# A change to a kernel

A Trainium2 kernel in raw Bass. Each change is traced through the code before it is run; then its result is given, and at the end why.

## The inputs

The reference program's inputs, by name, type and shape:

~~~text
x: float32 [16, 128, 128]
fside_Bx1x1024x16_0: float32 [16, 1, 128, 16]
cond_1024: float32 [16, 128]
L0_cond_W: float32 [128, 128]
L0_cond_fc_bias: float32 [128]
L0_ffn_W1: float32 [512, 128]
L0_ffn_b1: float32 [512]
L0_ffn_W2: float32 [128, 512]
L0_ffn_b2: float32 [128]
L1_cond_Wxz: float32 [128, 128]
L1_cond_bxz: float32 [128]
L1_cond_Whz: float32 [128, 128]
L1_cond_bhz: float32 [128]
L1_cond_Wxr: float32 [128, 128]
L1_cond_bxr: float32 [128]
L1_cond_Whr: float32 [128, 128]
L1_cond_bhr: float32 [128]
L1_cond_Wxh: float32 [128, 128]
L1_cond_bxh: float32 [128]
L1_cond_Whh: float32 [128, 128]
L1_cond_bhh: float32 [128]
L1_cond_Whq: float32 [128, 128]
L1_cond_bhq: float32 [128]
L1_ffn_router_w: float32 [32, 128]
L1_ffn_router_b: float32 [32]
L1_ffn_weights1: float32 [32, 128, 32]
L1_ffn_bias1: float32 [32, 32]
L1_ffn_weights2: float32 [32, 32, 128]
L1_ffn_bias2: float32 [32, 128]
~~~

## The kernel

This version passes the check below. Parts that the changes do not touch are left out, as marked.

~~~python
from contextlib import ExitStack
import numpy as np
import concourse.bass as bass
from concourse import mybir
F32 = mybir.dt.float32
BF16 = mybir.dt.bfloat16
F16 = mybir.dt.float16
U32 = mybir.dt.uint32
ALU = mybir.AluOpType
ACT = mybir.ActivationFunctionType
AX = mybir.AxisListType
B, T, C = 16, 128, 128
R = 16
FF = 4 * C
NF = FF // C
E, HE = 32, 32
NE = E * HE // 128
STEPS = 16
K = T // STEPS
N = STEPS * B
EPS = 1e-5
EXPERT_STEPS = dict(logits=3, choice=4, penalties=5, turn=6, hidden=7)
LAST_STEPS = dict(logits=2, choice=3, penalties=3, turn=4, hidden=5)
LOW_RANK_SCALE = 1.0 / (C * R)
OFF = 1e30
V_FC, V_COND, V_B1, V_B2, V_BHQ, V_E1 = 0, 1, 1 + B, 1 + B + NF, 2 + B + NF, 3 + B + NF
NV = V_E1 + NE
WXR, WXZ, WXH, WHR, WHZ, WHH, WHQ = range(7)
GATES = 3
def cols(k, n=N):
    return slice(k * n, (k + 1) * n) if isinstance(k, int) else bass.ds(k * n, n)
def build(nc, xT, vT, early, vectors, ffn, gru, gate_bias, consts, expand, router,
          w1, w2, bias1, bias2, outT):
    ctx = ExitStack()
    with ctx:
        def sb(name, shape, dt=F32):
            return ctx.enter_context(nc.sbuf_tensor(name, shape, dt))
        def bank(name):
            return ctx.enter_context(nc.psum_tensor(name, [128, 512], F32))
        def sem(name):
            return ctx.enter_context(nc.semaphore(name))
        x_sb = sb("x_sb", [128, B, T])
        v_sb = sb("v_sb", [R, B, C])
        wt_sb = sb("wt_sb", [128, C])
        vec = sb("vec", [128, NV])
        ffn_sb = sb("ffn_sb", [128, 2, FF])
        gru_sb = sb("gru_sb", [128, 7, C])
        gb_sb = sb("gb_sb", [3, 2, GATES, C])
        const_sb = sb("const_sb", [128, 128 + 96 + 3])
        expand_sb = sb("expand_sb", [E, NE * 128])
        router_sb = sb("router_sb", [128, 2, E])
        b1_sb = sb("b1_sb", [1, NE * 128])
        w1_sb = sb("w1_sb", [128, NE * 128])
        w2_sb = sb("w2_sb", [128, NE, C])
        b2_sb = sb("b2_sb", [96, C])
        weff = sb("weff", [128, B, C])
        seq_bias = sb("seq_bias", [128, B])
        pre = sb("pre", [128, 2, 4, T])
        g = sb("g", [128, T * B])
        g_hi = sb("g_hi", [128, T * B], F16)
# ... lines 61 to 66 left out
        nthr = sb("nthr", [128, 2])
        below = sb("below", [128, 2, FF], F16)
        wq16 = sb("wq16", [128, 2, FF], F16)
        wq = sb("wq", [128, 2, FF])
# ... lines 71 to 104 left out
        pen = sb("pen", [128, 2, 96], BF16)
        penT = sb("penT", [E, N], BF16)
        maskT = sb("maskT", [96, N], BF16)
        res = sb("res", [128, 2, N])
        y_last = sb("y_last", [128, 2, 128])
        y_last_hi = sb("y_last_hi", [128, 2, 128], F16)
        y_last_lo = sb("y_last_lo", [128, 2, 128], F16)
        lg_last = sb("lg_last", [128, 2, E])
        top_last = sb("top_last", [128, 2, 8])
        idx_last = sb("idx_last", [128, 2, 8], U32)
        pen_last = sb("pen_last", [128, 2, 96], BF16)
        penT_last = sb("penT_last", [E + 3, 2, 128], BF16)
        maskT_last = sb("maskT_last", [96, 2, 128], BF16)
        hid_last_hi = sb("hid_last_hi", [128, 2, NE, 128], F16)
        hid_last_lo = sb("hid_last_lo", [128, 2, NE, 128], F16)
        r_sb = sb("r_sb", [128, 2, B])
        z_sb = sb("z_sb", [128, 2, B])
        cand = sb("cand", [128, 2, B])
        keep = sb("keep", [128, 2, B])
        rh = sb("rh", [128, 2, B])
        zh = sb("zh", [128, 2, B])
        m = sb("m", [128, 2, B])
        rh_p = sb("rh_p", [128, 2, 2, B], F16)
        zh_p = sb("zh_p", [128, 2, 2, B], F16)
        m_p = sb("m_p", [128, 2, 2, B], F16)
        R_bank = [bank("R0"), bank("R1")]
        ZH_bank = [bank("ZH0"), bank("ZH1")]
        F_bank = [bank("F0"), bank("F1")]
        O_bank = bank("O")
        L_bank = bank("L")
        vv_bank = [F_bank[0], F_bank[1], R_bank[0], R_bank[1]]
        pre_bank = [ZH_bank[0], ZH_bank[1], O_bank, L_bank]
        maskT_ps = L_bank[:, 320:320 + N // 2].bitcast(BF16)
        last_hid_bank = [R_bank[0], ZH_bank[0], F_bank[0], F_bank[1]]
        last_out_bank = [R_bank[1], ZH_bank[1]]
        x_in = [sem(f"x_in{i}") for i in range(4)]
        v_in, early_in, vec_in, ffn_in, gru_in = (sem(n) for n in
            ("v_in", "early_in", "vec_in", "ffn_in", "gru_in"))
        gb_in, const_in, expand_in, router_in, w1_in, w2_in, b2_in = (sem(n) for n in
            ("gb_in", "const_in", "expand_in", "router_in", "w1_in", "w2_in", "b2_in"))
        ones_set = sem("ones_set")
        vv_mm, weff_made, pre_mm, pre_made, g_made = (sem(n) for n in
            ("vv_mm", "weff_made", "pre_mm", "pre_made", "g_made"))
        bias_made, asum_made, gamma_mm, thr_step, below_made, wq_made = (sem(n) for n in
            ("bias_made", "asum_made", "gamma_mm", "thr_step", "below_made", "wq_made"))
        gb_step, b2_step, ident_made, expand_made = (sem(n) for n in
            ("gb_step", "b2_step", "ident_made", "expand_made"))
        ffn_hid_mm, ffn_relu, ffn_out_mm, x1_made = (sem(n) for n in
            ("ffn_hid_mm", "ffn_relu", "ffn_out_mm", "x1_made"))
        proj_mm = sem("proj_mm")
        whq_mm, y2_made, logit_mm, logits_made, top_made, idx_made, pen_made = (sem(n) for n in
            ("whq_mm", "y2_made", "logit_mm", "logits_made", "top_made", "idx_made", "pen_made"))
        turn_mm, masks_made, exp_hid_mm, exp_relu, exp_out_mm, res_made, out_sent = (sem(n) for n in
            ("turn_mm", "masks_made", "exp_hid_mm", "exp_relu", "exp_out_mm", "res_made", "out_sent"))
        r_mm, z_mm, cand_mm = sem("r_mm"), sem("z_mm"), sem("cand_mm")
        r_made, z_made, cand_made = sem("r_made"), sem("z_made"), sem("cand_made")
        keep_made, h_made = sem("keep_made"), sem("h_made")
        rh_full, zh_full, m_full = sem("rh_full"), sem("zh_full"), sem("m_full")
        rh_hi, zh_hi, m_hi = sem("rh_hi"), sem("zh_hi"), sem("m_hi")
        rh_lo, zh_lo, m_lo = sem("rh_lo"), sem("zh_lo"), sem("m_lo")
        gru_hi_made, gru_lo_made = sem("gru_hi_made"), sem("gru_lo_made")
        wq16_made, ffn0_out = sem("wq16_made"), sem("ffn0_out")
        w1_hi_made, w2_hi_made, router_hi_made, w_lo_made = (sem(n) for n in
# ... lines 168 to 178 left out
        def hist_col(par, t):
            if t < 0:
                par, t = 1 - par, STEPS - 1
            return hist[:, par, t * B:(t + 1) * B]
        @block.sync
        def _(sp):
            sp.dma_start(v_sb[:], vT).then_inc(v_in, 16)
            for i in range(4):
                sp.dma_start(x_sb[:, 4 * i:4 * i + 4, :], xT[:, 4 * i:4 * i + 4, :]).then_inc(x_in[i], 16)
            sp.dma_start(router_sb[:], router).then_inc(router_in, 16)
            sp.dma_start(w2_sb[:], w2).then_inc(w2_in, 16)
            sp.dma_start(b2_sb[:], bias2).then_inc(b2_in, 16)
            sp.dma_start(b1_sb[:], bias1).then_inc(b1_in, 16)
            def store(f, par):
                sp.wait_ge(res_made, f + 1)
                sp.dma_start(outT[:, cols(f)], res[:, par, :]).then_inc(out_sent, 16)
                sp.wait_ge(out_sent, 16 * f + 16)
# ... lines 196 to 207 left out
        def _(pool):
# ... lines 209 to 212 left out
            def g_low(n):
                pool.wait_ge(g_hi_made, n)
                nc.gpsimd.tensor_tensor(g_lo[:, cols(n)], g[:, cols(n)], g_hi[:, cols(n)],
                                        ALU.subtract).then_inc(g_lo_made, 1)
            def x1_low(n):
                pool.wait_ge(x1_hi_made, n)
                nc.gpsimd.tensor_tensor(x1_lo[:], x1[:, cols(n)], x1_hi[:], ALU.subtract).then_inc(x1_lo_made, 1)
            def ffn_low(n, j):
                pool.wait_ge(ffn_hi, (n - 1) * NF + j + 1)
                nc.gpsimd.tensor_tensor(hid_lo[:, j, :], hid[:, j % 2, :], hid_hi[:, j, :],
                                        ALU.subtract).then_inc(ffn_lo, 1)
            def y_low(q):
                pool.wait_ge(y_hi_made, q + 1)
                nc.gpsimd.tensor_tensor(y_lo[:], y_sb[:], y_hi[:], ALU.subtract).then_inc(y_lo_made, 1)
            def expert_low(q, c):
                pool.wait_ge(exp_hi, q * NE + c + 1)
                nc.gpsimd.tensor_tensor(hid_lo[:, c % 4, :], hid[:, c % 2, :], hid_hi[:, c % 4, :],
                                        ALU.subtract).then_inc(exp_lo, 1)
# ... lines 231 to 251 left out
            g_low(1)
            def chunk(k, first, experts, ffn, more_g):
                if ffn:
                    ffn_low(k + 1, 0)
# ... lines 256 to 258 left out
                if ffn:
                    for j in range(2, NF):
                        ffn_low(k + 1, j)
                    x1_low(k + 1)
                if more_g and first:
                    g_low(k + 2)
                if first:
                    for hi_made, full, hi, lo in ((w1_hi_made, w1_sb[:], w1_hi[:], w1_lo[:]),
                                                  (w2_hi_made, w2_sb[:], w2_hi[:], w2_lo[:]),
# ... lines 268 to 280 left out
        def _(act):
# ... lines 282 to 284 left out
            act.dma_start(gru_sb[:], gru).then_inc(gru_in, 16)
            act.dma_start(expand_sb[:], expand).then_inc(expand_in, 16)
            act.dma_start(w1_sb[:], w1).then_inc(w1_in, 16)
            def ffn_hidden_relu(n, j):
                act.wait_ge(ffn_hid_mm, n * NF + j + 1)
                if j >= 2:
                    if isinstance(n, int) and n == 0:
                        act.wait_ge(ffn0_out, j - 1)
                    else:
                        act.wait_ge(ffn_lo, (n - 1) * NF + j - 1)
                nc.scalar.activation(hid[:, j % 2, :], F_bank[j % 2][:, 0:N], ACT.Relu,
                                     bias=vec[:, V_B1 + j:V_B1 + j + 1]).then_inc(ffn_relu, 1)
            def y_evacuate(q):
                act.wait_ge(whq_mm, q + 1)
                nc.scalar.activation(y_sb[:], L_bank[:, 0:N], ACT.Identity,
                                     bias=vec[:, V_BHQ:V_BHQ + 1]).then_inc(y2_made, 1)
            def expert_relu(q, c):
                act.wait_ge(exp_hid_mm, q * NE + c + 1)
                if c >= 2:
                    act.wait_ge(exp_lo, q * NE + c - 1)
                nc.scalar.activation(hid[:, c % 2, :], F_bank[c % 2][:, 0:N], ACT.Relu,
                                     bias=vec[:, V_E1 + c:V_E1 + c + 1]).then_inc(exp_relu, 1)
            def last_y_evacuate(h):
                act.wait_ge(last_y_mm, h + 1)
                nc.scalar.activation(y_last[:, h, :], L_bank[:, 0:128], ACT.Identity,
                                     bias=vec[:, V_BHQ:V_BHQ + 1]).then_inc(last_y, 1)
            def last_relu(h, c):
                act.wait_ge(last_hid_mm, h * NE + c + 2)
                nc.scalar.activation(hid_last_hi[:, h, c:c + 2, :],
                                     last_hid_bank[c // 2][:, 0:256].rearrange("p (c n) -> p c n", c=2),
                                     ACT.Relu).then_inc(last_hi, 1)
            for i in range(4):
                act.wait_ge(pre_made, i + 1)
                nc.scalar.activation(g[:].rearrange("p (t b) -> p b t", b=B)[:, 4 * i:4 * i + 4, :],
                                     pre[:, i % 2, :, :], ACT.Gelu).then_inc(g_made, 1)
            for j in range(NF):
                ffn_hidden_relu(0, j)
            def gru_chunk(k, par, experts, ffn, last=False):
                at = LAST_STEPS if last else EXPERT_STEPS
                for t in range(STEPS):
                    p = t % 2
                    act.wait_ge(r_mm, k * STEPS + t + 1)
                    nc.scalar.activation(r_sb[:, p, :], R_bank[par][:, t * B:(t + 1) * B],
                                         ACT.Sigmoid).then_inc(r_made, 1)
                    act.wait_ge(z_mm, k * STEPS + t + 1)
                    nc.scalar.activation(z_sb[:, p, :], ZH_bank[par][:, t * B:(t + 1) * B],
                                         ACT.Sigmoid).then_inc(z_made, 1)
                    if experts and t == 1:
                        y_evacuate(k - 1)
                    if last and t == 9:
                        last_y_evacuate(0)
                    act.wait_ge(cand_mm, k * STEPS + t + 1)
                    nc.scalar.activation(cand[:, p, :], ZH_bank[par][:, N + t * B:N + (t + 1) * B],
                                         ACT.Tanh).then_inc(cand_made, 1)
                    if ffn and t < NF:
                        ffn_hidden_relu(k + 1, t)
                    if experts and at["hidden"] <= t < at["hidden"] + NE:
                        expert_relu(k - 1, t - at["hidden"])
                    if last and 13 <= t:
                        last_relu(0, 2 * (t - 13))
            gru_chunk(0, 0, False, True)
            for k in range(1, K - 1):
                gru_chunk(k, k % 2, True, True)
            gru_chunk(K - 1, (K - 1) % 2, True, False, last=True)
            last_y_evacuate(1)
            last_relu(0, 6)
# ... lines 351 to 353 left out
        def _(dve):
            def x1_evacuate(n):
                if isinstance(n, int) and n == 0:
                    dve.wait_ge(ffn0_out, NF)
                else:
                    dve.wait_ge(ffn_out_mm, n)
                nc.vector.scalar_tensor_tensor(
                    out=x1[:, cols(n)].rearrange("p (t b) -> p t b", b=B),
                    in0=O_bank[:, 0:N].rearrange("p (t b) -> p t b", b=B),
                    scalar=vec[:, V_B2:V_B2 + 1],
                    in1=x_sb[:, :, cols(n, STEPS)].rearrange("p b t -> p t b"),
                    op0=ALU.add, op1=ALU.add).then_inc(x1_made, 1)
            def logits(q):
                dve.wait_ge(logit_mm, q + 1)
                nc.vector.tensor_tensor(
                    lg[:], L_bank[:, N:N + 2 * E].rearrange("p (i e) -> p i e", i=2),
                    router_sb[:, 1:2, :].broadcast_to([128, 2, E]), ALU.add).then_inc(logits_made, 1)
            def best_logit(q):
                dve.wait_ge(logits_made, q + 1)
                for i in range(2):
                    nc.vector.max(top[:, i, :], lg[:, i, :]).then_inc(top_made, 1)
            def best_expert(q):
                dve.wait_ge(top_made, 2 * q + 2)
                for i in range(2):
                    nc.vector.max_index(idx[:, i, :], top[:, i, :], lg[:, i, :]).then_inc(idx_made, 1)
            def penalties(q):
                dve.wait_ge(idx_made, 2 * q + 2)
                for i in range(2):
                    nc.vector.tensor_scalar(pen[:, i, :], const_sb[:, 128:224], idx[:, i, 0:1], 1.0,
                                            ALU.is_equal, ALU.subtract).then_inc(pen_made, 1)
            def masks(q):
                dve.wait_ge(turn_mm, q + 1)
                nc.vector.tensor_copy(penT[:], maskT_ps[0:E, :]).then_inc(masks_made, 1)
                nc.vector.tensor_scalar(maskT[:], maskT_ps[0:96, :], 1.0, None, ALU.add).then_inc(masks_made, 1)
            def finish(f, par):
                dve.wait_ge(exp_out_mm, f * NE + NE)
                if not isinstance(f, int) or f >= 2:
                    dve.wait_ge(out_sent, f * 16 - 16)
                nc.vector.scalar_tensor_tensor(out=res[:, par, :], in0=O_bank[:, 0:N], scalar=0.0,
                                               in1=x1[:, cols(f)], op0=ALU.max,
                                               op1=ALU.add).then_inc(res_made, 1)
            def g_high(n):
                nc.vector.tensor_copy(g_hi[:, cols(n)], g[:, cols(n)]).then_inc(g_hi_made, 1)
            def x1_high(n):
                dve.wait_ge(x1_made, n + 1)
                nc.vector.tensor_copy(x1_hi[:], x1[:, cols(n)]).then_inc(x1_hi_made, 1)
            def ffn_high(n, j):
                dve.wait_ge(ffn_relu, n * NF + j + 1)
                nc.vector.tensor_copy(hid_hi[:, j, :], hid[:, j % 2, :]).then_inc(ffn_hi, 1)
            def y_high(q):
                dve.wait_ge(y2_made, q + 1)
                nc.vector.tensor_copy(y_hi[:], y_sb[:]).then_inc(y_hi_made, 1)
            def expert_high(q, c):
                dve.wait_ge(exp_relu, q * NE + c + 1)
                if c >= 4:
                    dve.wait_ge(exp_out_mm, q * NE + c - 3)
                nc.vector.tensor_copy(hid_hi[:, c % 4, :], hid[:, c % 2, :]).then_inc(exp_hi, 1)
            def last_y_parts(h):
                dve.wait_ge(last_y, h + 1)
                nc.vector.tensor_copy(y_last_hi[:, h, :], y_last[:, h, :]).then_inc(last_y_hi, 1)
                dve.wait_ge(last_y_hi, h + 1)
                nc.vector.tensor_tensor(y_last_lo[:, h, :], y_last[:, h, :], y_last_hi[:, h, :],
                                        ALU.subtract).then_inc(last_y_lo, 1)
            def last_best_logit(h):
                dve.wait_ge(last_logit_mm, h + 1)
                nc.vector.tensor_tensor(lg_last[:, h, :], L_bank[:, N:N + E], router_sb[:, 1, :],
                                        ALU.add).then_inc(last_logits, 1)
                dve.wait_ge(last_logits, h + 1)
                nc.vector.max(top_last[:, h, :], lg_last[:, h, :]).then_inc(last_top, 1)
            def last_best_expert(h):
                dve.wait_ge(last_top, h + 1)
                nc.vector.max_index(idx_last[:, h, :], top_last[:, h, :], lg_last[:, h, :]).then_inc(last_idx, 1)
            def last_penalties(h):
                dve.wait_ge(last_idx, h + 1)
                nc.vector.tensor_scalar(pen_last[:, h, :], const_sb[:, 128:224], idx_last[:, h, 0:1], 1.0,
                                        ALU.is_equal, ALU.subtract).then_inc(last_pen, 1)
            def make_last_masks(h):
                dve.wait_ge(last_turn_mm, h + 1)
                nc.vector.tensor_copy(penT_last[0:E, h, :], maskT_ps[0:E, 0:128]).then_inc(last_masks, 1)
                nc.vector.tensor_scalar(maskT_last[:, h, :], maskT_ps[0:96, 0:128], 1.0, None,
                                        ALU.add).then_inc(last_masks, 1)
            def last_low(h, c):
                dve.wait_ge(last_hi, (h * NE + c) // 2 + 1)
                nc.vector.scalar_tensor_tensor(
                    out=hid_last_lo[:, h, c:c + 2, :],
                    in0=last_hid_bank[c // 2][:, 0:256].rearrange("p (c n) -> p c n", c=2), scalar=0.0,
                    in1=hid_last_hi[:, h, c:c + 2, :], op0=ALU.max, op1=ALU.subtract).then_inc(last_lo, 1)
            def last_finish(h):
                dve.wait_ge(last_out_mm, h + 1)
                if h == 0:
                    dve.wait_ge(out_sent, (K - 1) * 16 - 16)
                half = slice(h * 128, (h + 1) * 128)
                nc.vector.scalar_tensor_tensor(
                    out=res[:, (K - 1) % 2, half], in0=last_out_bank[h][:, 0:128], scalar=0.0,
                    in1=x1[:, (K - 1) * N + h * 128:(K - 1) * N + (h + 1) * 128],
                    op0=ALU.max, op1=ALU.add).then_inc(last_res, 1)
            dve.wait_ge(vec_in, 16)
            nc.vector.tensor_scalar(seq_bias[:], vec[:, V_COND:V_COND + B], vec[:, V_FC:V_FC + 1], None,
                                    ALU.add).then_inc(bias_made, 1)
            h0 = vec[:, V_COND:V_COND + B]
            nc.vector.tensor_copy(hist[:, 1, (STEPS - 1) * B:N], h0).then_inc(h_made, 1)
            nc.vector.tensor_copy(m_p[:, 0, 0, :], h0).then_inc(m_hi, 1)
            dve.wait_ge(m_hi, 1)
            nc.vector.tensor_tensor(m_p[:, 0, 1, :], h0, m_p[:, 0, 0, :], ALU.subtract).then_inc(m_lo, 1)
            def effective_weights(i):
                dve.wait_ge(vv_mm, i + 1)
                nc.vector.scalar_tensor_tensor(
                    out=weff[:, 4 * i:4 * i + 4, :],
                    in0=vv_bank[i][:].rearrange("p (b c) -> p b c", b=4), scalar=LOW_RANK_SCALE,
                    in1=wt_sb[:].rearrange("p (o c) -> p o c", o=1).broadcast_to([128, 4, C]),
                    op0=ALU.mult, op1=ALU.add).then_inc(weff_made, 1)
            def pre_activations(i):
                dve.wait_ge(pre_mm, i + 1)
                if i >= 2:
                    dve.wait_ge(g_made, i - 1)
                nc.vector.tensor_tensor(
                    pre[:, i % 2, :, :], pre_bank[i][:].rearrange("p (b t) -> p b t", b=4),
                    seq_bias[:, 4 * i:4 * i + 4].rearrange("p (b o) -> p b o", o=1).broadcast_to([128, 4, T]),
                    ALU.add).then_inc(pre_made, 1)
            def below_threshold(w):
                nc.vector.tensor_scalar(below[:, w, :], ffn_sb[:, w, :], nthr[:, w:w + 1], None,
                                        ALU.is_lt).then_inc(below_made, 1)
            def ternary(w):
                dve.wait_ge(below_made, w + 1)
                nc.vector.scalar_tensor_tensor(out=wq[:, w, :], in0=ffn_sb[:, w, :], scalar=thr[:, w:w + 1],
                                               in1=below[:, w, :], op0=ALU.is_gt,
                                               op1=ALU.subtract).then_inc(wq_made, 1)
            dve.wait_ge(early_in, 16)
            effective_weights(0)
            effective_weights(1)
            dve.wait_ge(ffn_in, 16)
            nc.vector.tensor_reduce(asum[:], ffn_sb[:], AX.X, ALU.add,
                                    apply_absolute_value=True).then_inc(asum_made, 1)
            effective_weights(2)
            dve.wait_ge(gamma_mm, 1)
            nc.vector.tensor_scalar(gam[:], F_bank[0][:, 0:2], 1.0 / (FF * C), EPS,
                                    ALU.mult, ALU.add).then_inc(thr_step, 1)
            dve.wait_ge(thr_step, 1)
            nc.vector.tensor_scalar(thr[:], gam[:], 0.5, None, ALU.mult).then_inc(thr_step, 1)
            nc.vector.tensor_scalar(nthr[:], gam[:], -0.5, None, ALU.mult).then_inc(thr_step, 1)
            dve.wait_ge(thr_step, 3)
            dve.wait_ge(bias_made, 1)
            pre_activations(0)
            below_threshold(0)
            effective_weights(3)
            below_threshold(1)
            pre_activations(1)
            ternary(0)
            pre_activations(2)
            ternary(1)
            pre_activations(3)
            dve.wait_ge(wq_made, 2)
            nc.vector.tensor_copy(wq16[:], wq[:]).then_inc(wq16_made, 1)
            dve.wait_ge(gru_in, 16)
            nc.vector.tensor_copy(gru_hi[:], gru_sb[:, 0:WHQ, :]).then_inc(gru_hi_made, 1)
            dve.wait_ge(gru_hi_made, 1)
            nc.vector.tensor_tensor(gru_lo[:], gru_sb[:, 0:WHQ, :], gru_hi[:], ALU.subtract).then_inc(gru_lo_made, 1)
            dve.wait_ge(g_made, 4)
            g_high(1)
            x1_evacuate(0)
            def router_constants(t):
                if t == 1:
                    nc.vector.tensor_copy(ident[:], const_sb[:, 0:128]).then_inc(ident_made, 1)
                if t == 2:
                    dve.wait_ge(expand_in, 16)
                    nc.vector.tensor_scalar(expand_off[0:E, :], expand_sb[:], OFF, None, ALU.mult).then_inc(expand_made, 1)
                if t in (3, 5):
                    dve.wait_ge(w1_in, 16)
                    half = slice((t // 4) * 512, (t // 4 + 1) * 512)
                    nc.vector.tensor_copy(w1_hi[:, half], w1_sb[:, half]).then_inc(w1_hi_made, 1)
                if t in (8, 9):
                    dve.wait_ge(w2_in, 16)
                    half = slice((t - 8) * NE // 2, (t - 7) * NE // 2)
                    nc.vector.tensor_copy(w2_hi[:, half, :], w2_sb[:, half, :]).then_inc(w2_hi_made, 1)
                if t == 12:
                    nc.vector.memset(penT_last[E:E + 3, :, :], 1.0).then_inc(b1_ones, 1)
                if t == 6:
                    nc.vector.tensor_copy(router_hi[:], router_sb[:, 0, :]).then_inc(router_hi_made, 1)
                    dve.wait_ge(b2_in, 16)
                    nc.vector.tensor_copy(b2part[:, 0, :], b2_sb[:]).then_inc(b2_step, 1)
                if t == 7:
                    dve.wait_ge(b2_step, 1)
                    nc.vector.tensor_tensor(b2res[:, 0, :], b2_sb[:], b2part[:, 0, :], ALU.subtract).then_inc(b2_step, 1)
                if t == 10:
                    dve.wait_ge(b2_step, 2)
                    nc.vector.tensor_copy(b2part[:, 1, :], b2res[:, 0, :]).then_inc(b2_step, 1)
                if t == 11:
                    dve.wait_ge(b2_step, 3)
                    nc.vector.tensor_tensor(b2res[:, 1, :], b2res[:, 0, :], b2part[:, 1, :], ALU.subtract).then_inc(b2_step, 1)
                if t == 13:
                    dve.wait_ge(b2_step, 4)
                    nc.vector.tensor_copy(b2part[:, 2, :], b2res[:, 1, :]).then_inc(b2_step, 1)
                if t == 14:
                    dve.wait_ge(b2_step, 5)
                    for i in range(3):
                        rows = slice(32 * i, 32 * i + 32)
                        nc.vector.tensor_copy(bias2_3[rows, :], b2part[rows, i, :]).then_inc(b2_step, 1)
            def bias1_parts(quarter, i):
# ... lines 552 to 557 left out
                if i == 0:
                    ins = nc.vector.tensor_copy(parts[:, 0, :], b1_sb[:, at])
                if i == 1:
                    ins = nc.vector.tensor_tensor(rest[:, 0, :], b1_sb[:, at], parts[:, 0, :], ALU.subtract)
                if i == 2:
                    ins = nc.vector.tensor_copy(parts[:, 1, :], rest[:, 0, :])
                if i == 3:
                    ins = nc.vector.tensor_tensor(rest[:, 1, :], rest[:, 0, :], parts[:, 1, :], ALU.subtract)
                if i == 4:
                    ins = nc.vector.tensor_copy(parts[:, 2, :], rest[:, 1, :])
                ins.then_inc(b1_step, 1)
            def gru_chunk(k, par, first, experts, ffn, fin, more_g, last=False):
                at = LAST_STEPS if last else EXPERT_STEPS
                for t in range(STEPS):
# ... lines 572 to 590 left out
                    dve.wait_ge(cand_made, step + 1)
                    nc.vector.tensor_tensor(m_p[:, q, 0, :], keep[:, p, :], cand[:, p, :], ALU.mult).then_inc(m_hi, 1)
                    nc.vector.tensor_tensor(m[:, q, :], keep[:, p, :], cand[:, p, :], ALU.mult).then_inc(m_full, 1)
                    dve.wait_ge(m_full, step + 1)
                    nc.vector.tensor_tensor(m_p[:, q, 1, :], m[:, q, :], m_p[:, q, 0, :],
                                            ALU.subtract).then_inc(m_lo, 1)
                    nc.vector.tensor_tensor(h_new, zh[:, q, :], m[:, q, :], ALU.add).then_inc(h_made, 1)
                    if first:
                        router_constants(t)
                    if fin and t == 0:
                        finish(k - 2, par)
                    if experts and t == at["logits"]:
                        logits(k - 1)
# ... lines 604 to 615 left out
                            best_expert(k - 1)
                        if t == at["penalties"]:
                            penalties(k - 1)
                        if t == at["turn"]:
                            masks(k - 1)
                        if at["hidden"] <= t < at["hidden"] + NE:
                            expert_high(k - 1, t - at["hidden"])
                    if ffn and t == 4:
                        x1_evacuate(k + 1)
                    if more_g and t == 9:
                        g_high(k + 2)
                    if 1 <= k <= NE * 128 // N and 10 <= t < 15:
                        bias1_parts(k - 1, t - 10)
                    if last and t == 9:
                        last_y_parts(0)
                    if last and t == 10:
                        last_best_logit(0)
                    if last and t == 11:
                        last_best_expert(0)
                        last_penalties(0)
                    if last and 13 <= t < 15:
                        last_low(0, 2 * (t - 13))
            dve.wait_ge(router_in, 16)
            gru_chunk(0, 0, True, False, True, False, True)
            gru_chunk(1, 1, False, True, True, False, True)
            for k in range(2, K - 1):
                gru_chunk(k, k % 2, False, True, True, True, k + 2 < K)
            gru_chunk(K - 1, (K - 1) % 2, False, True, False, True, False, last=True)
            last_low(0, 4)
            last_y_parts(1)
            last_low(0, 6)
            finish(K - 2, K % 2)
            last_best_logit(1)
            last_best_expert(1)
            last_penalties(1)
            make_last_masks(1)
            last_finish(0)
            for c in range(0, NE, 2):
                last_low(1, c)
            last_finish(1)
        @block.tensor
        def _(pe):
            mm = nc.tensor.matmul
            def three(out, w_hi, w_lo, a_hi, a_lo, stop, wait_lo=None, start=False):
                mm(out, w_lo, a_hi, start=start, stop=False)
                mm(out, w_hi, a_hi, start=False, stop=False)
                if wait_lo:
                    pe.wait_ge(*wait_lo)
                return mm(out, w_hi, a_lo, start=False, stop=stop)
            def ffn_hidden(n, j):
                if j == 0:
                    pe.wait_ge(g_hi_made, n)
                    pe.wait_ge(g_lo_made, n)
                if j >= 2:
                    pe.wait_ge(ffn_relu, n * NF + j - 1)
                w = wq16[:, 0, j * 128:(j + 1) * 128]
                mm(F_bank[j % 2][:, 0:N], w, g_hi[:, cols(n)], start=True, stop=False)
                mm(F_bank[j % 2][:, 0:N], w, g_lo[:, cols(n)], start=False, stop=True).then_inc(ffn_hid_mm, 1)
            def ffn_out(n, j):
                w = wq16[:, 1, j * 128:(j + 1) * 128]
                pe.wait_ge(ffn_hi, (n - 1) * NF + j + 1)
                mm(O_bank[:, 0:N], w, hid_hi[:, j, :], start=(j == 0), stop=False)
                pe.wait_ge(ffn_lo, (n - 1) * NF + j + 1)
                i = mm(O_bank[:, 0:N], w, hid_lo[:, j, :], start=False, stop=(j == NF - 1))
                if j == NF - 1:
                    i.then_inc(ffn_out_mm, 1)
            def projection(par, gate):
                return [R_bank[par][:, 0:N], ZH_bank[par][:, 0:N], ZH_bank[par][:, N:2 * N]][gate]
            def project_bias(par, gate):
                mm(projection(par, gate), gbias3[:, gate * C:(gate + 1) * C], ones3[:], start=(gate < 2), stop=False,
                   skip_group_check=True)
            def project_first(gate):
                mm(projection(0, gate), gru_sb[:, WXR + gate, :], x1[:, cols(0)], start=False, stop=False,
                   skip_group_check=True)
            def project_high(n, par, gate):
                if gate == 0:
                    pe.wait_ge(x1_hi_made, n)
                mm(projection(par, gate), gru_lo[:, WXR + gate, :], x1_hi[:], start=False, stop=False,
                   skip_group_check=True)
                mm(projection(par, gate), gru_hi[:, WXR + gate, :], x1_hi[:], start=False, stop=False,
                   skip_group_check=True)
            def project_low(n, par, gate):
                if gate == 0:
                    pe.wait_ge(x1_lo_made, n)
                mm(projection(par, gate), gru_hi[:, WXR + gate, :], x1_lo[:], start=False, stop=False,
                   skip_group_check=True)
            def whq(q, par, half):
                at = slice(half * (N // 2), (half + 1) * (N // 2))
                i = mm(L_bank[:, at], gru_sb[:, WHQ, :], hist[:, par, at], start=True, stop=True)
                if half == 1:
                    i.then_inc(whq_mm, 1)
            def router_logits(q):
                pe.wait_ge(y_lo_made, q + 1)
                for i in range(2):
                    out, tok = L_bank[:, N + i * E:N + (i + 1) * E], slice(i * 128, (i + 1) * 128)
                    mm(out, y_lo[:, tok], router_hi[:], start=True, stop=False)
                    mm(out, y_hi[:, tok], router_hi[:], start=False, stop=False)
                    ins = mm(out, y_hi[:, tok], router_lo[:], start=False, stop=True)
                ins.then_inc(logit_mm, 1)
            def turn_masks(q):
                pe.wait_ge(pen_made, 2 * q + 2)
                for i in range(2):
                    ins = nc.tensor.transpose(maskT_ps[0:96, i * 128:(i + 1) * 128], pen[:, i, :], ident[:])
                ins.then_inc(turn_mm, 1)
            def expert_hidden(q, c):
                if c >= 2:
                    pe.wait_ge(exp_relu, q * NE + c - 1)
                block_c = slice(c * 128, (c + 1) * 128)
                three(F_bank[c % 2][:, 0:N], w1_hi[:, block_c], w1_lo[:, block_c], y_hi[:], y_lo[:], False, start=True)
                if c == 0:
                    pe.wait_ge(masks_made, 2 * q + 1)
                mm(F_bank[c % 2][:, 0:N], expand_off[0:E, block_c], penT[:], start=False,
                   stop=True).then_inc(exp_hid_mm, 1)
            def expert_bias2(q):
                pe.wait_ge(masks_made, 2 * q + 2)
                mm(O_bank[:, 0:N], bias2_3[:], maskT[:], start=True, stop=False)
            def expert_out(q, c):
                pe.wait_ge(exp_hi, q * NE + c + 1)
                three(O_bank[:, 0:N], w2_hi[:, c, :], w2_lo[:, c, :], hid_hi[:, c % 4, :], hid_lo[:, c % 4, :],
                      c == NE - 1, (exp_lo, q * NE + c + 1)).then_inc(exp_out_mm, 1)
            def last_whq(h):
                mm(L_bank[:, 0:128], gru_sb[:, WHQ, :], hist[:, (K - 1) % 2, h * 128:(h + 1) * 128],
                   start=True, stop=True).then_inc(last_y_mm, 1)
            def last_router_logits(h):
                pe.wait_ge(last_y_lo, h + 1)
                out = L_bank[:, N:N + E]
                mm(out, y_last_lo[:, h, :], router_hi[:], start=True, stop=False)
                mm(out, y_last_hi[:, h, :], router_hi[:], start=False, stop=False)
                mm(out, y_last_hi[:, h, :], router_lo[:], start=False, stop=True).then_inc(last_logit_mm, 1)
            def last_turn_masks(h):
                pe.wait_ge(last_pen, h + 1)
                nc.tensor.transpose(maskT_ps[0:96, 0:128], pen_last[:, h, :], ident[:]).then_inc(last_turn_mm, 1)
            def last_hidden(h, c):
                if c == 0:
                    pe.wait_ge(last_masks, 2 * h + 2)
                if h == 1 and c % 2 == 0:
                    pe.wait_ge(last_lo, c // 2 + 1)
                out = last_hid_bank[c // 2][:, (c % 2) * 128:(c % 2 + 1) * 128]
                block_c = slice(c * 128, (c + 1) * 128)
                mm(out, expand_off[:, block_c], penT_last[:, h, :], start=True, stop=False)
                three(out, w1_hi[:, block_c], w1_lo[:, block_c], y_last_hi[:, h, :], y_last_lo[:, h, :],
                      True).then_inc(last_hid_mm, 1)
            def last_out(h, c):
                out = last_out_bank[h][:, 0:128]
                if c == 0:
                    mm(out, bias2_3[:], maskT_last[:, h, :], start=True, stop=False)
                if c % 2 == 0:
                    pe.wait_ge(last_lo, (h * NE + c) // 2 + 1)
                ins = three(out, w2_hi[:, c, :], w2_lo[:, c, :], hid_last_hi[:, h, c, :],
                            hid_last_lo[:, h, c, :], c == NE - 1)
                if c == NE - 1:
                    ins.then_inc(last_out_mm, 1)
            def product(out, gate, part, low=False):
                if not low:
                    mm(out, gru_lo[:, WHR + gate, :], part, start=False, stop=False, skip_group_check=True)
                return mm(out, gru_hi[:, WHR + gate, :], part, start=False, stop=low, skip_group_check=True)
            def low_rank(i):
                for b in range(4 * i, 4 * i + 4):
                    ins = mm(vv_bank[i][:, (b % 4) * C:(b % 4 + 1) * C], v_sb[:, b, :], v_sb[:, b, :],
                             start=True, stop=True)
                ins.then_inc(vv_mm, 1)
            def pre_product(i):
                pe.wait_ge(weff_made, i + 1)
                pe.wait_ge(x_in[i], 16)
                for b in range(4 * i, 4 * i + 4):
                    ins = mm(pre_bank[i][:, (b % 4) * T:(b % 4 + 1) * T], weff[:, b, :], x_sb[:, b, :],
                             start=True, stop=True)
                ins.then_inc(pre_mm, 1)
            pe.wait_ge(v_in, 16)
            low_rank(0)
            low_rank(1)
            pre_product(0)
            low_rank(2)
            pe.wait_ge(asum_made, 1)
            pe.wait_ge(ones_set, 2)
            mm(F_bank[0][:, 0:2], ones[:], asum[:], start=True, stop=True).then_inc(gamma_mm, 1)
            pre_product(1)
            low_rank(3)
            pre_product(2)
            pre_product(3)
            pe.wait_ge(g_made, 4)
            pe.wait_ge(wq_made, 2)
            def first_hidden(j):
                if j >= 2:
                    pe.wait_ge(ffn_relu, j - 1)
                mm(F_bank[j % 2][:, 0:N], wq[:, 0, j * 128:(j + 1) * 128], g[:, cols(0)],
                   start=True, stop=True).then_inc(ffn_hid_mm, 1)
            def first_out(j):
                pe.wait_ge(ffn_relu, j + 1)
                mm(O_bank[:, 0:N], wq[:, 1, j * 128:(j + 1) * 128], hid[:, j % 2, :],
                   start=(j == 0), stop=(j == NF - 1)).then_inc(ffn0_out, 1)
            first_hidden(0)
            first_hidden(1)
            for j in range(NF):
                first_out(j)
                if j + 2 < NF:
                    first_hidden(j + 2)
            pe.wait_ge(gru_in, 16)
            pe.wait_ge(gb_step, 10)
            pe.wait_ge(x1_made, 1)
            for gate in range(GATES):
                project_bias(0, gate)
                project_first(gate)
            pe.wait_ge(gru_lo_made, 1)
            pe.wait_ge(wq16_made, 1)
            def gru_chunk(k, par, first, experts, ffn, fin, last=False):
                when = LAST_STEPS if last else EXPERT_STEPS
                for t in range(STEPS):
                    q = t % 2
                    step = k * STEPS + t
                    at = slice(t * B, (t + 1) * B)
                    r_out, z_out = R_bank[par][:, at], ZH_bank[par][:, at]
                    if not (first and t == 0):
                        pe.wait_ge(zh_lo, step)
                        product(r_out, 0, zh_p[:, q, 0, :])
                        product(r_out, 0, zh_p[:, q, 1, :], low=True)
                    pe.wait_ge(m_hi, step + 1)
                    product(r_out, 0, m_p[:, q, 0, :])
                    if not (first and t == 0):
                        product(z_out, 1, zh_p[:, q, 0, :])
                        product(z_out, 1, zh_p[:, q, 1, :], low=True)
                    product(z_out, 1, m_p[:, q, 0, :])
                    pe.wait_ge(m_lo, step + 1)
                    product(r_out, 0, m_p[:, q, 1, :], low=True).then_inc(r_mm, 1)
                    product(z_out, 1, m_p[:, q, 1, :], low=True).then_inc(z_mm, 1)
                    if ffn and t < NF:
                        ffn_hidden(k + 1, t)
                    if experts and t == 0:
                        whq(k - 1, 1 - par, 0)
                    if experts and not last and t == when["logits"]:
                        router_logits(k - 1)
                    if ffn and t == 4:
                        for gate in range(GATES):
                            project_bias(1 - par, gate)
                    if ffn and t == 6:
                        project_high(k + 1, 1 - par, 0)
                    if experts and t == when["turn"]:
                        turn_masks(k - 1)
                    if experts and when["hidden"] <= t < when["hidden"] + NE:
                        expert_hidden(k - 1, t - when["hidden"])
                    if ffn and t == 15:
                        project_high(k + 1, 1 - par, 2)
                        project_low(k + 1, 1 - par, 2)
                    if last and t == 10:
                        last_router_logits(0)
                    if last and 13 <= t:
                        last_hidden(0, 2 * (t - 13))
                        last_hidden(0, 2 * (t - 13) + 1)
                    pe.wait_ge(z_made, step + 1)
                    pe.wait_ge(rh_hi, step + 1)
                    c_out = ZH_bank[par][:, N + t * B:N + (t + 1) * B]
                    product(c_out, 2, rh_p[:, q, 0, :])
                    pe.wait_ge(rh_lo, step + 1)
                    product(c_out, 2, rh_p[:, q, 1, :], low=True).then_inc(cand_mm, 1)
                    if experts and t == 0:
                        whq(k - 1, 1 - par, 1)
                    if fin and t == 1:
# ... lines 873 to 917 left out
def kernel(x, fside_Bx1x1024x16_0, cond_1024, L0_cond_W, L0_cond_fc_bias, L0_ffn_W1, L0_ffn_b1,
# ... lines 919 to 928 left out
    arrays = {
# ... lines 930 to 938 left out
        "consts": np.concatenate([np.eye(128, dtype=f32), np.tile(np.arange(E, dtype=f32), (128, 3)),
# ... lines 940 to 949 left out
    args = [nc.dram_tensor(n, v.shape, mybir.dt.from_np(v.dtype), kind="ExternalInput").ap()
            for n, v in arrays.items()]
    out = nc.dram_tensor("outT", (C, T * B), F32, kind="ExternalOutput").ap()
# ... lines 953 to 956 left out
~~~

## The check

Each version is built for the chip and then run in the instruction-level simulator with its race detector on. The run must end, and the outputs must be finite and agree with the reference within bounds. A version can fail by a data race, a semaphore race, a deadlock, NaN or inf, wrong values, a read of memory that it has not written, or a refusal by the build. The simulator fills memory that was never written with NaN and refuses most reads of bytes that still belong to an earlier tile. The race detector takes semaphore waits and drains, with what follows from them, as order. Queue order serves between TensorE's matmuls and transposes, except in the row-tile case below; on another engine it does not order a compute instruction's write after an earlier compute instruction's read, whatever the distance. It also counts as data races, when nothing orders them, two engines on one PSUM bank and 32-partition quadrant, reads included; two matmuls from different row tiles of one tiling mode into one bank and quadrant; and two Pool instructions in which different Q7 cores both read or both write the same 16 partitions, the cores being counted from each operand's start partition. A wait on an engine's compute instruction covers its earlier compute instructions. Most reads of SBUF or PSUM bytes last written under another tensor's name are refused, padding included.

## Change 1, to the kernel above

~~~diff
--- before.py
+++ after.py
@@ -21,7 +21,9 @@
 EPS = 1e-5
 EXPERT_STEPS = dict(logits=3, choice=4, penalties=5, turn=6, hidden=7)
 LAST_STEPS = dict(logits=2, choice=3, penalties=3, turn=4, hidden=5)
+PRE_GROUPS = [range(0, 4), range(4, 8), range(8, 12), range(12, 14), range(14, 16)]
 LOW_RANK_SCALE = 1.0 / (C * R)
+KEEP_WARM = 6
 OFF = 1e30
 V_FC, V_COND, V_B1, V_B2, V_BHQ, V_E1 = 0, 1, 1 + B, 1 + B + NF, 2 + B + NF, 3 + B + NF
 NV = V_E1 + NE
@@ -133,7 +135,7 @@
         O_bank = bank("O")
         L_bank = bank("L")
         vv_bank = [F_bank[0], F_bank[1], R_bank[0], R_bank[1]]
-        pre_bank = [ZH_bank[0], ZH_bank[1], O_bank, L_bank]
+        pre_bank = [ZH_bank[0], ZH_bank[1], O_bank, L_bank, R_bank[0]]
         maskT_ps = L_bank[:, 320:320 + N // 2].bitcast(BF16)
         last_hid_bank = [R_bank[0], ZH_bank[0], F_bank[0], F_bank[1]]
         last_out_bank = [R_bank[1], ZH_bank[1]]
@@ -313,10 +315,10 @@
                 nc.scalar.activation(hid_last_hi[:, h, c:c + 2, :],
                                      last_hid_bank[c // 2][:, 0:256].rearrange("p (c n) -> p c n", c=2),
                                      ACT.Relu).then_inc(last_hi, 1)
-            for i in range(4):
+            for i, seqs in enumerate(PRE_GROUPS):
                 act.wait_ge(pre_made, i + 1)
-                nc.scalar.activation(g[:].rearrange("p (t b) -> p b t", b=B)[:, 4 * i:4 * i + 4, :],
-                                     pre[:, i % 2, :, :], ACT.Gelu).then_inc(g_made, 1)
+                nc.scalar.activation(g[:].rearrange("p (t b) -> p b t", b=B)[:, seqs.start:seqs.stop, :],
+                                     pre[:, i % 2, 0:len(seqs), :], ACT.Gelu).then_inc(g_made, 1)
             for j in range(NF):
                 ffn_hidden_relu(0, j)
             def gru_chunk(k, par, experts, ffn, last=False):
@@ -466,9 +468,10 @@
                 dve.wait_ge(pre_mm, i + 1)
                 if i >= 2:
                     dve.wait_ge(g_made, i - 1)
+                seqs, n = PRE_GROUPS[i], len(PRE_GROUPS[i])
                 nc.vector.tensor_tensor(
-                    pre[:, i % 2, :, :], pre_bank[i][:].rearrange("p (b t) -> p b t", b=4),
-                    seq_bias[:, 4 * i:4 * i + 4].rearrange("p (b o) -> p b o", o=1).broadcast_to([128, 4, T]),
+                    pre[:, i % 2, 0:n, :], pre_bank[i][:, 0:n * T].rearrange("p (b t) -> p b t", b=n),
+                    seq_bias[:, seqs.start:seqs.stop].rearrange("p (b o) -> p b o", o=1).broadcast_to([128, n, T]),
                     ALU.add).then_inc(pre_made, 1)
             def below_threshold(w):
                 nc.vector.tensor_scalar(below[:, w, :], ffn_sb[:, w, :], nthr[:, w:w + 1], None,
@@ -502,13 +505,14 @@
             pre_activations(2)
             ternary(1)
             pre_activations(3)
+            pre_activations(4)
             dve.wait_ge(wq_made, 2)
             nc.vector.tensor_copy(wq16[:], wq[:]).then_inc(wq16_made, 1)
             dve.wait_ge(gru_in, 16)
             nc.vector.tensor_copy(gru_hi[:], gru_sb[:, 0:WHQ, :]).then_inc(gru_hi_made, 1)
             dve.wait_ge(gru_hi_made, 1)
             nc.vector.tensor_tensor(gru_lo[:], gru_sb[:, 0:WHQ, :], gru_hi[:], ALU.subtract).then_inc(gru_lo_made, 1)
-            dve.wait_ge(g_made, 4)
+            dve.wait_ge(g_made, len(PRE_GROUPS))
             g_high(1)
             x1_evacuate(0)
             def router_constants(t):
@@ -644,10 +648,10 @@
             last_low(0, 4)
             last_y_parts(1)
             last_low(0, 6)
-            finish(K - 2, K % 2)
             last_best_logit(1)
             last_best_expert(1)
             last_penalties(1)
+            finish(K - 2, K % 2)
             make_last_masks(1)
             last_finish(0)
             for c in range(0, NE, 2):
@@ -775,10 +779,11 @@
                              start=True, stop=True)
                 ins.then_inc(vv_mm, 1)
             def pre_product(i):
-                pe.wait_ge(weff_made, i + 1)
-                pe.wait_ge(x_in[i], 16)
-                for b in range(4 * i, 4 * i + 4):
-                    ins = mm(pre_bank[i][:, (b % 4) * T:(b % 4 + 1) * T], weff[:, b, :], x_sb[:, b, :],
+                seqs = PRE_GROUPS[i]
+                pe.wait_ge(weff_made, seqs.start // 4 + 1)
+                pe.wait_ge(x_in[seqs.start // 4], 16)
+                for j, b in enumerate(seqs):
+                    ins = mm(pre_bank[i][:, j * T:(j + 1) * T], weff[:, b, :], x_sb[:, b, :],
                              start=True, stop=True)
                 ins.then_inc(pre_mm, 1)
             pe.wait_ge(v_in, 16)
@@ -793,7 +798,11 @@
             low_rank(3)
             pre_product(2)
             pre_product(3)
-            pe.wait_ge(g_made, 4)
+            pre_product(4)
+            pe.wait_ge(below_made, 1)
+            for _ in range(KEEP_WARM):
+                mm(F_bank[1][:], below[:, 0, 0:128], below[:, 0, :], start=True, stop=True)
+            pe.wait_ge(g_made, len(PRE_GROUPS))
             pe.wait_ge(wq_made, 2)
             def first_hidden(j):
                 if j >= 2:
@@ -812,10 +821,11 @@
                     first_hidden(j + 2)
             pe.wait_ge(gru_in, 16)
             pe.wait_ge(gb_step, 10)
-            pe.wait_ge(x1_made, 1)
             for gate in range(GATES):
                 project_bias(0, gate)
-                project_first(gate)
+            pe.wait_ge(x1_made, 1)
+            project_first(0)
+            project_first(1)
             pe.wait_ge(gru_lo_made, 1)
             pe.wait_ge(wq16_made, 1)
             def gru_chunk(k, par, first, experts, ffn, fin, last=False):
@@ -838,6 +848,8 @@
                     pe.wait_ge(m_lo, step + 1)
                     product(r_out, 0, m_p[:, q, 1, :], low=True).then_inc(r_mm, 1)
                     product(z_out, 1, m_p[:, q, 1, :], low=True).then_inc(z_mm, 1)
+                    if first and t == 0:
+                        project_first(2)
                     if ffn and t < NF:
                         ffn_hidden(k + 1, t)
                     if experts and t == 0:
~~~

### Trace

1. Hunks in order.
 - Constants: `PRE_GROUPS` has five ranges of 4, 4, 4, 2, 2 sequences; `KEEP_WARM = 6`.
 - `pre_bank` gains a fifth entry, `R_bank[0]`.
 - ACT Gelu loop: five trips, `g` columns by group, `pre[:, i % 2, 0:len(seqs), :]`, five increments of `g_made`.
 - `pre_activations`: width `n`, bank slice `0:n * T`, bias slice by group.
 - DVE calls: a fifth `pre_activations(4)`; `g_made` is awaited at 5.
 - DVE tail: `finish(K - 2, ...)` moves behind `last_penalties(1)`.
 - `pre_product`: waits on `weff_made` and `x_in` at `seqs.start // 4`.
 - PE prologue: `pre_product(4)`, a wait on `below_made`, six matmuls into `F_bank[1]`, `g_made` at 5.
 - PE: the three `project_bias` calls precede the `x1_made` wait; only `project_first(0)` and `(1)` follow it.
 - PE chunk: `project_first(2)` at step 0 of the first chunk, behind the `z_mm` increment.

2. Shapes of the groups. Group 0: start 0, n = 4, bank columns 0:512, `weff_made >= 1`, `x_in[0]`. Group 2: start 8, `weff_made >= 3`, `x_in[2]`. Group 3: start 12, n = 2, columns 0:256, `weff_made >= 4`, `x_in[3]`. Group 4: start 14, 14 // 4 = 3, so the same two waits, met again. The sequences 0 to 15 are each covered once, and `seq_bias[:, 14:16]` and `g` at b = 14:16 match.

3. Is `R_bank[0]` free for group 4? It held `vv_bank[2]`, read by `effective_weights(2)`, the third `weff_made` increment. `pe.wait_ge(weff_made, seqs.start // 4 + 1)` asks for 4, and a wait on a DVE instruction covers the earlier ones, so that read is over. The next writer of the bank is `project_bias(0, 0)`. It is behind `pe.wait_ge(g_made, len(PRE_GROUPS))`; the fifth `g_made` follows ACT's wait on `pre_made` 5, which is the DVE read of `R_bank[0]`. Both ends are ordered.

4. The two `pre` slots. `pre_activations(4)` overwrites slot 0, last read by Gelu trip 2. Its guard `dve.wait_ge(g_made, i - 1)` asks for 3, which is that trip. Trip 3 on slot 1 asks for 2, which is Gelu trip 1. No cycle arises: ACT needs only `pre_made`, and DVE needs earlier Gelu trips, `vv_mm` and `pre_mm`, whose PE waits are on `weff_made` and loads. `effective_weights(3)` stands on DVE ahead of `pre_activations(1)`, so group 3 and group 4 on PE are not held by their own consumers.

5. The warm-up matmuls. Operands: `below[:, 0, 0:128]` stationary and `below[:, 0, :]` moving, both F16 in SBUF, K = 128, N = 512. The output `F_bank[1][:]` is 512 fp32, exactly one 2 KiB bank, which the Trainium skill's PSUM page allows for one matmul. `below` slot 0 is written by `below_threshold(0)` with `below_made` 1, and PE waits for 1. DVE also reads that slot in `ternary(0)`; two reads do no harm. The earlier reader of `F_bank[1]` is `effective_weights(1)`, covered by `weff_made` at 4. The later writer is `first_hidden(1)` with `start=True`, on the same engine with the same full row span, where PE order serves. The junk in columns 0:256 is therefore overwritten before ACT reads those columns after `ffn_hid_mm` 2.

6. The moved `finish(6, 0)`. It waits for `exp_out_mm` 56 and `out_sent` 80. Stores up to f = 5 belong to `finish(5, 1)`, done at step 0 of the last chunk. Then `last_finish(0)` waits for `out_sent` 96, which store 5 supplies, so store 6 is not needed there. The printed last-half writers on PE use `L_bank`, `last_hid_bank` and `last_out_bank`, none of them `O_bank`, so the later read of `O_bank` meets no printed writer. The calling sequence of PE's tail is left out and is not judged.

7. Accumulation flags after the split. `project_bias` uses `start=(gate < 2)`. Gate 0 starts `R_bank[0]`. Gate 1 starts `ZH_bank[0]` and clears the bits of the whole bank. Gate 2 writes columns 256:512 with `start=False` onto clear bits, hence overwrites. `project_first(0..2)` then add. Addition into gate 2 after the z products at columns 0:16 uses other columns and no start. The first candidate product comes later than `project_first(2)` in PE order, so the sum is complete before `cand_mm`. Values come out as before.

8. Who else touches `ZH_bank[0]` while `project_first(2)` runs? On PE at k = 0, t = 0, the order is `product(z_out, 1, m_p[:, q, 1, :], low=True).then_inc(z_mm, 1)`, then `project_first(2)`, whose output `projection(0, 2)` is `ZH_bank[0][:, 256:512]`, all 128 partitions. On ACT: `act.wait_ge(z_mm, 1)`, then a Sigmoid reading `ZH_bank[0][:, 0:16]`, all 128 partitions, then `z_made`. The columns are disjoint, but the bank and all four quadrants are the same.

9. Does a wait separate them? PE's next wait in the printed order is `pe.wait_ge(z_made, step + 1)`, which stands below the new call, in front of `c_out`. `ffn_hidden(k + 1, 0)` waits too, on `g_hi_made` and `g_lo_made`, but also after the call. ACT's read needs only `z_mm` 1, raised by the matmul just ahead of `project_first(2)`. Neither waits for the other. The Trainium skill's PSUM page says that disjoint columns in one bank and quadrant still collide, and that a TensorE write against a ScalarE read raises the error. The old placement, before any step of the chunk, finished ahead of the read through PE order and `z_mm`.

10. Could ACT be late enough to make it harmless? That would be timing, not order: ACT may still be in the r Sigmoid when `z_mm` rises, yet no semaphore says so, and the detector counts unordered accesses.

11. Remaining places. The early `project_bias` calls write `R_bank[0]` and `ZH_bank[0]` after `g_made` 5, with their DVE reads complete; `gb_step` 10 still guards the bias operand. `x1_made` 1 still precedes every `project_first`.

12. Weighing: the group split, the warm-up and the moved `finish` each close on a wait. The one open place is `project_first(2)` on `ZH_bank[0]` against ACT's z Sigmoid at step 0, unordered on every schedule. It should be reported as a PSUM bank conflict, and no earlier failure is seen.

Verdict before the run: it fails with a data race (chance of passing: 4 in 100).

### Result

The version failed with a data race.

~~~text
PsumBankConflict: PSUM bank conflict (core 0): Activation READ(ZH0) and the earlier PE WRITE(ZH0) both use PSUM bank 2, partitions 0-31, and nothing orders them: the earlier instruction is PE instruction #59 and engine Activation is only synchronized with PE instructions through #58.
Prior Instruction I-4441 :  PE Matmult out=[dt.float32@ZH0_set+256:[[512, 128], [1, 256]]] in=[dt.float32@x1_set:[[2048, 128], [1, 256]], dt.float32@gru_sb_set+256:[[896, 128], [1, 128]]] start_tensor_calc=False stop_tensor_calc=False tile_size=(128, 128) tile_position=(0, 0) 
Current Instruction I-362 : ACT Activation wait:S[z_mm]>=1 out=[dt.float32@z_sb_set:[[32, 128], [1, 16]]] in=[dt.float32@ZH0_set:[[512, 128], [1, 16]], 0, 1, 0] func=ActivationFunctionType.Sigmoid  update:S[z_made]++1
~~~

## Trying a fix

Steps 8 and 9 found this fault. The current access is ACT's `z_sb` Sigmoid, waiting on `z_mm` 1. The earlier access is PE matmul #59 into `ZH0` at +256, `project_first(2)`. The order reaches only #58, the matmul that raises `z_mm`.

~~~diff
--- before.py
+++ after.py
@@ -849,6 +849,4 @@
                     product(r_out, 0, m_p[:, q, 1, :], low=True).then_inc(r_mm, 1)
                     product(z_out, 1, m_p[:, q, 1, :], low=True).then_inc(z_mm, 1)
-                    if first and t == 0:
-                        project_first(2)
                     if ffn and t < NF:
                         ffn_hidden(k + 1, t)
@@ -875,4 +873,6 @@
                         last_hidden(0, 2 * (t - 13) + 1)
                     pe.wait_ge(z_made, step + 1)
+                    if first and t == 0:
+                        project_first(2)
                     pe.wait_ge(rh_hi, step + 1)
                     c_out = ZH_bank[par][:, N + t * B:N + (t + 1) * B]
~~~

With `project_first(2)` behind `z_made` 1, ACT's z read is complete. ACT next reads `ZH0` after `cand_mm` 1, which is later in PE order. The sum keeps its operands and still precedes the candidate products. `z_made` depends on no new PE work, so no cycle arises. The remaining risk is a second fault in the group split, the warm-up or the moved `finish`, whose surroundings are partly left out; the printed waits close each. Chance of passing: 93 in 100.

The patched version passed the check.

The pass confirms that `project_first(2)` behind `z_made` 1 is ordered against ACT's read (not run on a chip). The patch cures the fault, using a wait already there; it gives up that projection's overlap with the z Sigmoid. By the code, placing it ahead of the z product that raises `z_mm` would also do. "the printed waits close each" says too much: for the moved `finish`, PE's tail calls are left out. No hunk was tested alone.

## Why change 1 failed

The check's rule decides: two engines on one PSUM bank and quadrant need an order between them, reads included, whatever the columns. Before the change the matmul ran ahead of the chunk, so `z_mm` covered it.

The PSUM page of the Trainium skill says that a TensorE write against a ScalarE read on one bank and quadrant raises `PSUM_COLLISION`, disjoint columns included, and that colliding reads mostly return wrong data. A chip would be harmed when the two overlap in time (not run).

The trace in hindsight. The verdict before the run was right, and steps 8 and 9 decided it.

Step 9 has one false phrase: "PE's next wait in the printed order is `pe.wait_ge(z_made, step + 1)`". With `ffn` set, `ffn_hidden(1, 0)` meets `pe.wait_ge(g_hi_made, n)` first, as the step's own next sentence admits; both stand after the write, so the finding holds. Step 4's list of PE waits is incomplete: ahead of `pre_product(1)` PE also waits on `asum_made` and `ones_set`; DVE raises `asum_made` ahead of every `pre_activations`, so that wait closes no cycle; the lines that raise `ones_set` are left out. Its list of DVE waits lacks `gamma_mm`, which PE raises once those two are met. PE's call of the first chunk is left out.

The patched version keeps the group split, the warm-up and the moved `finish`, so those closings agree with its pass. Step 6 left PE's unprinted tail open, so step 12 says too much where it has the moved `finish` close on a wait.

To carry over. When a matmul is moved behind the one that raises a semaphore, check whether the engine released by that semaphore reads or writes the same PSUM bank and quadrant, even at other columns, with no other order between the two.
